# Keeping the segment-number row of the routed scatter in the constant PSUM bank beside the column iota and the shifted-key scratch

A Trainium2 kernel in Tile, reviewed for correctness before it was run.

## The reference

~~~python
import numpy as np
import jax
import jax.numpy as jnp
def _softmax(x, axis=-1):
    return jax.nn.softmax(x, axis=axis)
def _gelu(x):
    return jax.nn.gelu(x, approximate=True)
def _silu(x):
    return jax.nn.silu(x)
def _sigmoid(x):
    return jax.nn.sigmoid(x)
def _layernorm(x, axis=-1, eps=1e-05):
    m = jnp.mean(x, axis=axis, keepdims=True)
    v = jnp.var(x, axis=axis, keepdims=True)
    return (x - m) / jnp.sqrt(v + eps)
def _scatter_add(tgt, idx, src, axis=0):
    return tgt.at[idx].add(src)
def _segment_sum(src, seg, n):
    return jax.ops.segment_sum(src, seg, n)
kernel_name = 'mk_gnn_resnorm_d1_gnn_r8_859a8e'
def setup_inputs(seed: int=0):
    np.random.seed(seed)
    _w = jnp.asarray
    def _rec_inputs():
        import jax
        import jax.numpy as jnp
        _gk = jax.random.key(seed)
        x = -0.0003713 + 1 * jax.random.normal(jax.random.fold_in(_gk, 1), (12500, 128), jnp.float32)
        src = jax.random.randint(jax.random.fold_in(_gk, 2), (200000,), 0, 12500, jnp.int32)
        dst = jax.random.randint(jax.random.fold_in(_gk, 3), (200000,), 0, 12500, jnp.int32)
        _o = jnp.argsort(dst, stable=True)
        src = src[_o]
        dst = dst[_o]
        edge_type_8 = jax.random.randint(jax.random.fold_in(_gk, 12), (200000,), 0, 8, jnp.int32)
        return (x, src, dst, edge_type_8)
    x, src, dst, edge_type_8 = _rec_inputs()
    def _L0_gnn_setup():
        import jax, jax.numpy as jnp
        import numpy as np
        N_NODES = 12500
        N_EDGES = 200000
        HIDDEN = 128
        N_REL = 8
        N_BASES = 8
        N_LAYERS = 2
        def _rgcn_conv(x, src, dst, et, basis, comp, root, bias):
            W = jnp.einsum('rb,bio->rio', comp, basis)
            xw = jnp.einsum('ni,rio->nro', x, W)
            msgs = xw[src, et]
            seg = dst * N_REL + et
            summed = jax.ops.segment_sum(msgs, seg, num_segments=N_NODES * N_REL)
            cnt = jax.ops.segment_sum(jnp.ones((msgs.shape[0],), x.dtype), seg, num_segments=N_NODES * N_REL)
            mean = summed / jnp.maximum(cnt, 1.0)[:, None]
            agg = mean.reshape(N_NODES, N_REL, HIDDEN).sum(axis=1)
            return agg + x @ root + bias
        key = jax.random.key(seed)
        ks = jax.random.split(key, 8)
        x = jax.random.normal(ks[0], (N_NODES, HIDDEN), dtype=jnp.float32)
        edge_index = jax.random.randint(ks[1], (2, N_EDGES), 0, N_NODES, dtype=jnp.int64)
        edge_type = jax.random.randint(ks[2], (N_EDGES,), 0, N_REL, dtype=jnp.int64)
        s = 1.0 / np.sqrt(HIDDEN)
        basis = jax.random.normal(ks[3], (N_LAYERS, N_BASES, HIDDEN, HIDDEN), dtype=jnp.float32) * s
        comp = jax.random.normal(ks[4], (N_LAYERS, N_REL, N_BASES), dtype=jnp.float32) * (1.0 / np.sqrt(N_BASES))
        root = jax.random.normal(ks[5], (N_LAYERS, HIDDEN, HIDDEN), dtype=jnp.float32) * s
        bias = jnp.zeros((N_LAYERS, HIDDEN), dtype=jnp.float32)
        return {'x': x, 'edge_index': edge_index, 'edge_type': edge_type, 'basis': basis, 'comp': comp, 'root': root, 'bias': bias}
    _L0_gnn_all = _L0_gnn_setup()
    _L0_gnn_in = {k: v for k, v in _L0_gnn_all.items() if k in ('basis', 'comp', 'root', 'bias')}
    del _L0_gnn_all
    return {'x': x, 'src': src, 'dst': dst, 'edge_type_8': edge_type_8, 'L0_gnn_basis': _L0_gnn_in['basis'], 'L0_gnn_comp': _L0_gnn_in['comp'], 'L0_gnn_root': _L0_gnn_in['root'], 'L0_gnn_bias': _L0_gnn_in['bias']}
def reference(x, src, dst, edge_type_8, L0_gnn_basis, L0_gnn_comp, L0_gnn_root, L0_gnn_bias):
    import jax
    import jax.numpy as jnp
    def _L0_gnn_ref(x, edge_index, edge_type, basis, comp, root, bias):
        import jax, jax.numpy as jnp
        import numpy as np
        N_NODES = 12500
        N_EDGES = 200000
        HIDDEN = 128
        N_REL = 8
        N_BASES = 8
        N_LAYERS = 2
        def _rgcn_conv(x, src, dst, et, basis, comp, root, bias):
            W = jnp.einsum('rb,bio->rio', comp, basis)
            xw = jnp.einsum('ni,rio->nro', x, W)
            msgs = xw[src, et]
            seg = dst * N_REL + et
            summed = jax.ops.segment_sum(msgs, seg, num_segments=N_NODES * N_REL)
            cnt = jax.ops.segment_sum(jnp.ones((msgs.shape[0],), x.dtype), seg, num_segments=N_NODES * N_REL)
            mean = summed / jnp.maximum(cnt, 1.0)[:, None]
            agg = mean.reshape(N_NODES, N_REL, HIDDEN).sum(axis=1)
            return agg + x @ root + bias
        src, dst = (edge_index[0], edge_index[1])
        h = x
        for l in range(N_LAYERS):
            h_new = _rgcn_conv(h, src, dst, edge_type, basis[l], comp[l], root[l], bias[l])
            h_new = jax.nn.relu(h_new)
            h = h_new + h
        return h
    edge_index = jnp.stack([src, dst])
    x = _layernorm(x + _L0_gnn_ref(x, edge_index, edge_type_8, L0_gnn_basis, L0_gnn_comp, L0_gnn_root, L0_gnn_bias), axis=-1)
    return x
_drawn_inputs = setup_inputs
def setup_inputs(seed=0):
    import zlib
    import numpy as np
    out = dict(_drawn_inputs(seed))
    spreads = {'L0_gnn_bias': (0.0, 0.1)}
    factors = {}
    for name, (base, spread) in spreads.items():
        noise = np.random.default_rng([zlib.crc32(name.encode()), seed]).standard_normal(out[name].shape)
        drawn = base * np.exp(spread * noise) if base else spread * noise
        out[name] = jnp.asarray(drawn.astype(out[name].dtype))
    for name, factor in factors.items():
        out[name] = (out[name] * factor).astype(out[name].dtype)
    return out
~~~

## The kernel before

This version passed the check below.

Parts that the change does not touch are left out, as marked.

~~~python
from contextlib import ExitStack
import concourse.bass as bass
import concourse.tile as tile
from concourse import mybir
from concourse.masks import make_identity
from concourse._compat import with_exitstack
F32 = mybir.dt.float32
F16 = mybir.dt.float16
I32 = mybir.dt.int32
BF16 = mybir.dt.bfloat16
AF = mybir.ActivationFunctionType
ALU = mybir.AluOpType
AX = mybir.AxisListType
PSUM = bass.MemoryType.PSUM
DRAM = bass.MemoryType.DRAM
P_MAX = 128
@with_exitstack
def general_path(
    ctx: ExitStack,
    tc: tile.TileContext,
    x: bass.AP,
    src: bass.AP,
# ... lines 23 to 29 left out
):
    nc = tc.nc
    P = 128
    N, D = x.shape
    E = src.shape[0]
    L, NB = basis.shape[0], basis.shape[1]
    R = comp.shape[1]
    NT = (N + P - 1) // P
    G = 4
    NACC = 2
    T = -(-E // (P * G)) * G
    NG = T // G
    FULL = E // T
    TAIL = E - FULL * T
    ROWS = NT * P * R
    SPARE = N * R + R
    assert SPARE + P <= ROWS and D == P and FULL == P - 1 and R * NT <= 1024
    const = ctx.enter_context(tc.tile_pool(name="g_const", bufs=1))
    dram = ctx.enter_context(tc.tile_pool(name="g_dram", bufs=1, space=DRAM))
    src_i = const.tile([P, T], I32, name="src_i")
    key_f = const.tile([P, T], F32, name="key_f")
    lo_h = const.tile([P, T], F16, name="lo_h")
    hk_f = const.tile([P, T], F32, name="hk_f")
    pad0 = 96
    with tc.tile_pool(name="g_edges", bufs=1) as ep:
        dst_i = ep.tile([P, T], I32, name="dst_i")
        et_i = ep.tile([P, T], I32, name="et_i")
# ... lines 57 to 61 left out
        ia = ep.tile([P, T], I32, name="ia")
        fa = ep.tile([P, T], F32, name="fa")
        etf = ep.tile([P, T], F32, name="etf")
# ... lines 65 to 69 left out
        ib = ep.tile([P, T], I32, name="ib")
        fb = ep.tile([P, T], F32, name="fb")
# ... lines 72 to 74 left out
    ident = const.tile([P, P], F32, name="ident")
    make_identity(nc, ident)
    jmp = const.tile([P, P], I32, name="jmp")
    nc.gpsimd.iota(jmp, pattern=[[1, P]], base=0, channel_multiplier=-1)
    earlier = const.tile([P, P], F32, name="earlier")
    nc.vector.tensor_scalar(earlier, jmp, 0.0, None, op0=ALU.is_lt)
    lo_io = const.tile([P, P], F16, name="lo_io")
    nc.gpsimd.iota(lo_io, pattern=[[1, P]], base=0, channel_multiplier=0,
                   allow_small_or_imprecise_dtypes=True)
    hk_io = const.tile([P, NT * R], F16, name="hk_io")
    nc.gpsimd.iota(hk_io, pattern=[[1, NT * R]], base=0, channel_multiplier=0,
                   allow_small_or_imprecise_dtypes=True)
    spare = const.tile([P, 1], F32, name="spare")
    nc.gpsimd.iota(spare, pattern=[[0, 1]], base=SPARE, channel_multiplier=1,
                   allow_small_or_imprecise_dtypes=True)
    eps = const.tile([P, 1], F32, name="eps")
    nc.vector.memset(eps, 1e-5)
    FREE = ROWS * D // P
    ZC = FREE // 14
    accs = [[dram.tile([ROWS, D], F32, name=f"acc{l}_{i}") for i in range(NACC)] for l in range(L)]
    h1_d = dram.tile([N, D], F32, name="h1_d")
# ... lines 96 to 100 left out
    w_sb = const.tile([P, L, R + 1, D], F32, name="w_sb")
    bias_sb = const.tile([P, L, D], F32, name="bias_sb")
    x_sb = const.tile([P, NT, D], F32, name="x_sb")
    h1_sb = const.tile([P, NT, D], F32, name="h1_sb")
    inv = const.tile([P, NT * R], F32, name="inv")
    idx = const.tile([P, T], I32, name="idx")
    def weights():
        with tc.tile_pool(name="g_wload", bufs=1) as wp:
            comp_sb = wp.tile([P, L * R * NB], F32, name="comp_sb")
# ... lines 110 to 113 left out
            for l in range(L):
                b_sb = wp.tile([P, NB, D], F32, name="b_sb")
# ... lines 116 to 125 left out
        NF = N // P
# ... lines 127 to 131 left out
    def edges(l, table, cnt):
        AHEAD = 3
        with ExitStack() as es:
            gp = es.enter_context(tc.tile_pool(name=f"g_gp{l}", bufs=AHEAD + 2))
            wk = es.enter_context(tc.tile_pool(name=f"g_wk{l}", bufs=2))
            pk_p = es.enter_context(tc.tile_pool(name=f"g_pk{l}", bufs=3, space=PSUM))
            pa_p = es.enter_context(tc.tile_pool(name=f"g_pa{l}", bufs=3, space=PSUM))
            rows = {}
            def gather(g):
                rows[g] = gp.tile([P, G, D], F32, name="rows")
# ... lines 142 to 148 left out
            for g in range(NG):
                ts = slice(g * G, (g + 1) * G)
                pk = pk_p.tile([P, G, P], F32, name="pk")
# ... lines 152 to 154 left out
                same = wk.tile([P, G, P], F32, name="same", bufs=3)
                nc.vector.tensor_tensor(same, pk, key_f[:, ts].unsqueeze(2).to_broadcast([P, G, P]),
                                        op=ALU.is_equal)
                if l == 0:
                    dup = wk.tile([P, G, P], F32, name="dup")
                    nc.vector.tensor_tensor(dup, same, earlier[:, None, :].to_broadcast([P, G, P]),
                                            op=ALU.mult)
                    n_dup = wk.tile([P, G], F32, name="n_dup")
                    nc.vector.tensor_reduce(n_dup, dup, axis=AX.X, op=ALU.max)
                    off = wk.tile([P, G], F32, name="off")
# ... lines 165 to 167 left out
                    lo1 = wk.tile([P, G, P], F16, name="lo1")
# ... lines 169 to 171 left out
                    hk1 = wk.tile([P, G, NT * R], F16, name="hk1")
# ... lines 173 to 182 left out
                pa = pa_p.tile([P, G, D], F32, name="pa")
                for j in range(G):
                    nc.tensor.matmul(pa[:, j, :], same[:, j, :], xg[:, j, :], start=True, stop=True)
                sums = gp.tile([P, G, D], F32, name="sums")
# ... lines 187 to 195 left out
    def nodes(l, h_sb):
        last = l == L - 1
        with ExitStack() as es:
            sp = es.enter_context(tc.tile_pool(name=f"g_sp{l}", bufs=2))
            wk = es.enter_context(tc.tile_pool(name=f"g_nw{l}", bufs=2))
            pt_p = es.enter_context(tc.tile_pool(name=f"g_pt{l}", bufs=2, space=PSUM))
            po_p = es.enter_context(tc.tile_pool(name=f"g_po{l}", bufs=2, space=PSUM))
            for nt in range(NT):
# ... lines 204 to 206 left out
                for i in range(NACC):
                    si = sp.tile([P, R * D], F32, name=f"s{i}")
# ... lines 209 to 211 left out
                diag = wk.tile([P, R, P], F32, name="diag")
# ... lines 213 to 215 left out
                mT = wk.tile([P, R + 1, P], F32, name="mT")
                for r0 in range(0, R + 1, 4):
                    r1 = min(r0 + 4, R + 1)
                    pt = pt_p.tile([P, 4, P], F32, name=f"pt{r0}", bufs=2)
# ... lines 220 to 227 left out
                po = po_p.tile([P, D], F32, name="po")
                for r in range(R + 1):
                    nc.tensor.matmul(po[:n], mT[:, r, :n], w_sb[:, l, r, :], start=(r == 0), stop=(r == R))
                y = wk.tile([P, D], F32, name="y")
                nc.vector.tensor_add(y[:n], po[:n], bias_sb[:n, l, :])
                h_new = wk.tile([P, D], F32, name="h_new") if last else h1_sb[:, nt, :]
# ... lines 234 to 238 left out
                v = wk.tile([P, D], F32, name="v")
                nc.vector.tensor_add(v[:n], h_new[:n], x_sb[:n, nt, :])
                st = wk.tile([P, nc.vector.BN_STATS_DIM], F32, name="st")
                nc.vector.bn_stats(st[:n], v[:n])
                mv = wk.tile([P, nc.vector.BN_AGGR_DIM], F32, name="mv")
                nc.vector.bn_aggr(mv[:n], st[:n])
                rs = wk.tile([P, 1], F32, name="rs")
                nc.scalar.activation(rs[:n], mv[:n, 1:2], AF.Sqrt, bias=eps[:n])
                nc.vector.reciprocal(rs[:n], rs[:n])
                o = wk.tile([P, D], F32, name="o")
                nc.vector.tensor_scalar(o[:n], v[:n], mv[:n, 0:1], rs[:n], op0=ALU.subtract, op1=ALU.mult)
                nc.scalar.dma_start(out[n0:n0 + n, :], o[:n])
    with tc.tile_pool(name="g_cntp", bufs=1, space=PSUM) as cp:
        cnt = cp.tile([P, 2, 512], F32, name="cnt")
        with tc.tile_pool(name="g_zp", bufs=1) as zp:
            zeros = zp.tile([P, ZC], F32, name="zeros")
# ... lines 255 to 266 left out
class Plan:
    def __init__(self, tc, lanes):
        nc = tc.nc
        self.engines = {"PE": nc.tensor, "ACT": nc.scalar, "DVE": nc.vector, "POOL": nc.gpsimd, "SP": nc.sync}
        self.sems = {e: tc.alloc_semaphore(f"s_{e}") for e in self.engines}
        self.lanes = {}
        for kind, n in lanes.items():
            for i in range(n):
                self.sems[kind, i] = tc.alloc_semaphore(f"s_{kind}{i}")
# ... lines 276 to 364 left out
class Ring:
    def __init__(self, pool, n, shape, dtype, name):
        self.name, self.at = name, 0
        self.tiles = n if pool is None else [pool.tile(shape, dtype, name=f"{name}{i}") for i in range(n)]
    def take(self):
        i = self.at
        self.at = (i + 1) % len(self.tiles)
        return self.tiles[i], (self.name, i)
@with_exitstack
def ordered_path(
# ... lines 375 to 386 left out
):
    nc = tc.nc
    P = 128
    N, D = x.shape
    E = src.shape[0]
    L, NB = basis.shape[0], basis.shape[1]
    R = comp.shape[1]
    NT = (N + P - 1) // P
    K = P // R
    T = -(-E // P)
    LAST = E - (T - 1) * P
    B = -(-T // P)
    BF = T // P
    TL = T - BF * P
    Q = 8
    NQ = -(-T // Q)
    G = 8
    NG = -(-T // G)
    GB = P // G
    HALO = 48
    C = P + 2 * HALO
    W = P + HALO
    S4 = 4
    AHEAD = 5
    CLOSE = 2
    LATE = 6
    H = R // 2
    S = 8
    GN = P * S
    NX = -(-N // GN)
    HA = 24
    FIRST = 10
    TABLE = 50
    SOLO = 50
    FLAG = 100
    SOON = 16
    DONE = NT - 4
    FULL = NQ - 4
    BT = 4
    CAP = 32
    NW = 40
    GU = P // CAP
    NGH = -(-NT // 2)
    NTL = -(-NGH // GU)
    NGR = NTL * GU
    TU = 4
    SEG = R * NW
    BR = 2
    WHOLE = [[(b, v, GU) for v in range(u, u + TU)] for b in range(BR) for u in range(0, NTL - 1, TU)]
    REST = [(b, NTL - 1, NGH - (NTL - 1) * GU) for b in range(BR)]
    STEPS = WHOLE[:len(WHOLE) // 2] + [REST] + WHOLE[len(WHOLE) // 2:]
    NU = len(STEPS)
    EVERY = 4
    TURN = 4
    LATER = NT - 6
    FROM = 1
    ROUTED = list(range(FROM + 10 * EVERY // NU + 2, 192, EVERY))
    NR = len(ROUTED)
    SORT = 96
# ... lines 446 to 448 left out
    const = ctx.enter_context(tc.tile_pool(name="const", bufs=1))
    dram = ctx.enter_context(tc.tile_pool(name="dram", bufs=1, space=DRAM))
    psum = ctx.enter_context(tc.tile_pool(name="psum", bufs=1, space=PSUM))
    def keep(shape, dtype, name):
        return const.tile(shape, dtype, name=name)
    y_d = dram.tile([N * R, D], F32, name="y_d")
    w_d = dram.tile([L, R * D, D], F32, name="w_d")
    idx = keep([P, B * P], I32, "idx")
    idy = keep([P, B * P], I32, "idy")
    kr = keep([P, B * P], F32, "kr")
    w = keep([P, B * P], F32, "w")
# ... lines 460 to 465 left out
    ident = keep([P, P], F32, "ident")
    id_h = keep([P, P], F16, "id_h")
    jmp = keep([P, P], I32, "jmp")
    iota_f = keep([P, 2 * P], F32, "iota_f")
    part = keep([P, 1], I32, "part")
    over = {}
    at = HA * P
    def early(n, dtype, name, cells):
# ... lines 474 to 476 left out
        return lambda arena: arena[:, over[name][0]:over[name][1]].bitcast(dtype)
    eq_f = [early(S4 * 4 * C // 2, F16, f"eq{i}", [("eq", i, s) for s in range(S4)]) for i in range(2)]
    low_f = early(4 * C, I32, "low", ["low"])
    key_f = early(4 * C // 2, F16, "key", ["key"])
    b_f = early(L * NB * D, F32, "b_sb", [("b_sb", l) for l in range(L)])
    src_f = early(B * P, I32, "src_i", [("src", b) for b in range(B)] + [("src", BF, 1), ("pad", "src")])
    tu_f = [early(4 * P, F32, f"tu{i}", [("tu", i)] + [("tu", i, b) for b in range(4)]) for i in range(3)]
    dx_f = early(B * C, I32, "dx", [("dx", b) for b in range(B)] + [("dx", 0, n) for n in (1, 2, 3)]
                 + [("dx", BF, 1), ("pad", "dx")])
    ex_f = early(B * C, I32, "ex", [("ex", b) for b in range(B)] + [("ex", 0, n) for n in (1, 2, 3)]
                 + [("ex", BF, 1), ("pad", "ex")])
    arena = keep([P, max(at, NT * P)], F32, "arena")
# ... lines 489 to 513 left out
    NV = NR * Q
# ... lines 515 to 532 left out
    small = {n: keep([P, 1], t, n) for n, t in (
        ("nb_i", I32), ("nb_n", F32), ("p_in", I32), ("p_inf", F32), ("p_g", I32), ("p_gf", F32),
        ("p_r", I32), ("p_rf", F32), ("p_b", I32), ("p_bf", F32))}
    pick = keep([P, NB + K], F32, "pick")
    mix = keep([P, L * R], F32, "mix")
    mixer = keep([P, L * R, K], F32, "mixer")
    sel = keep([P, G, K], F32, "sel")
    spread = keep([P, B, GB], F32, "spread")
    rows_r = Ring(const, AHEAD + 2, [P, Q, D], F32, "rows")
    dm_t = keep([P, 2, Q * 2 * P], F32, "dm")
    sT_r = Ring(const, 2, [P, R, G, K], F32, "sT")
    pl_r = Ring(const, 3, [P, 2 * P], F32, "pl")
    ys_r = Ring(const, 4, [P, D], F32, "ys")
    carry_r = Ring(const, 2, [P, P], F32, "carry")
    id_k = keep([P, P], F32, "id_k")
    id_r = keep([P, P], F32, "id_r")
    nfirst = keep([P, B], F32, "nfirst")
    yr_r = Ring(const, 2, [P, R, D], F32, "y_row")
    xg_r = Ring(const, 2, [P, S, D], F32, "x_g")
    wide_r = Ring(const, 2, [P, GN], F32, "wide")
    st_r = Ring(const, 2, [P, S, nc.vector.BN_STATS_DIM + nc.vector.BN_AGGR_DIM + 1], F32, "st")
    bank = psum.tile([P, 4 * P], I32, name="cols")
    cols = bank[:, :P].bitcast(F16)
    key_p = bank[:, P:P + 2 * W].bitcast(F16).rearrange("p (b c) -> p b c", b=4)
    s_b = [(psum.tile([P, 4, P], F32, name=f"s{i}"), ("ps", i)) for i in range(2)]
    y_full = (psum.tile([P, 4, P], F32, name="y"), ("py", 0))
    y_b = [(y_full[0][:, 0, :], y_full[1])]
    po_b = [(psum.tile([P, 4, P], F32, name=f"po{i}"), ("po", i)) for i in range(2)]
    pt_b = (psum.tile([P, 4, P], F32, name="pt"), ("pt", 0))
    ct_b = (psum.tile([P, 4, P], F32, name="ct"), ("ct", 0))
    y_b.append((ct_b[0][:, 0, :], ct_b[1]))
    fails = keep([P, B + 6], F32, "fails")
    fix = keep([P, 3], F32, "fix")
    fix_i = keep([P, 1], I32, "fix_i")
    real = keep([P, B], F32, "real")
    part_f = keep([P, 1], F32, "part_f")
    span = keep([P, B], F32, "span")
    lsp = keep([P, 2], F32, "lsp")
    off = keep([P, B], F32, "off")
# ... lines 572 to 598 left out
    paused, pauses = tc.alloc_semaphore("s_pause"), [0]
# ... lines 600 to 659 left out
    def mixers():
        for op, val, a, f in ((ALU.logical_shift_right, 4, "p_b", "p_bf"), (ALU.bitwise_and, K - 1, "p_r", "p_rf")):
            vec(lambda op=op, val=val, a=a: nc.vector.tensor_single_scalar(small[a], part, val, op=op), ["part"], [a])
            vec(lambda a=a, f=f: nc.vector.tensor_copy(small[f], small[a]), [a], [f])
        vec(lambda: nc.vector.tensor_scalar(pick[:, :NB], iota_f[:, :NB], small["p_bf"], None, op0=ALU.is_equal),
            ["iota", "p_bf"], ["pick0"])
        vec(lambda: nc.vector.tensor_scalar(pick[:, NB:NB + K], iota_f[:, :K], small["p_rf"], None, op0=ALU.is_equal),
            ["iota", "p_rf"], ["pick1"])
        c3 = comp_sb.rearrange("p (m b) -> p m b", b=NB)
        vec(lambda: nc.vector.tensor_tensor(c3, c3, pick[:, None, :NB].to_broadcast([P, L * R, NB]), op=ALU.mult),
# ... lines 670 to 674 left out
    def weights(l, banks):
        o, oc = yr_r.tiles[l], ("y_row", l)
        of = o.rearrange("p r d -> p (r d)")
        for h in range(2):
# ... lines 679 to 702 left out
    def start():
# ... lines 704 to 706 left out
        load(src_i[:, 0, :], rows(src, 0, P, 0, P), [], [("src", 0)], "ACT")
        pool(lambda: nc.gpsimd.iota(jmp, pattern=[[1, P]], base=0, channel_multiplier=-1), [], ["jmp"])
        pool(lambda: nc.gpsimd.iota(part, pattern=[[0, 1]], base=0, channel_multiplier=1), [], ["part"])
        pool(lambda: nc.gpsimd.iota(iota_f, pattern=[[1, 2 * P]], base=0, channel_multiplier=0,
                                    allow_small_or_imprecise_dtypes=True), [], ["iota"])
        pool(lambda: nc.gpsimd.iota(dx[:, BF, :], pattern=[[1, C]], base=N - (TL - 1) * P - HALO - LAST,
                                    channel_multiplier=P), [], [("pad", "dx")])
        vec(lambda: nc.vector.memset(dx[0:1, 0, :HALO], -1), [], [("dx", 0)])
# ... lines 715 to 773 left out
    def counts(i, alone=False):
# ... lines 775 to 783 left out
        vec(lambda: nc.vector.tensor_single_scalar(low[:, :nb], dx[:, bs], 255, op=ALU.bitwise_and), dxc, ["low"])
        vec(in_turn([lambda b=b: nc.vector.scalar_tensor_tensor(key[:, b], low[:, b], float(R), ex[:, b0 + b],
                                                                op0=ALU.mult, op1=ALU.add) for b in range(nb)]),
            exc + ["low"], ["key"])
        vec(lambda: nc.vector.tensor_copy(bank[:, P:P + nb * W // 2].rearrange("p (b c) -> p b c", b=nb),
                                          key[:, :nb, :W].bitcast(I32)), ["key"], ["keyp"])
        yield
        for s0 in range(1, HALO, S4):
            ss = range(s0, min(s0 + S4, HALO))
            eq, ec = eqs.take()
            for s in ss:
                one = (lambda s=s, eq=eq, s0=s0: nc.vector.tensor_tensor(
                    eq[:, s - s0, :nb, HALO - s:HALO + P], key_p[:, :nb, HALO - s:HALO + P],
                    key[:, :nb, HALO:HALO + P + s], op=ALU.is_equal), ["key", "keyp"], [ec + (s - s0,)])
                if alone:
# ... lines 799 to 833 left out
        for b in range(b0, b1):
            vec(lambda b=b: nc.vector.tensor_scalar(nr[:, b - b0], dx[:, b, main], small["nb_n"],
                                                    float(-b * P * G), op0=ALU.subtract, op1=ALU.add),
                dxc + ["nb_n"], [nc_ + (b - b0,)])
        pt, pc = pt_b
# ... lines 839 to 846 left out
    def where():
        dxc = ends("dx", 0, B) + [("dx", 0, n) for n in (1, 2, 3)] + [("pad", "dx")]
        vec(lambda: nc.vector.tensor_copy(first, dx[:, :, HALO]), dxc, ["first"])
        for op, val, a, f in ((ALU.bitwise_and, G - 1, "p_in", "p_inf"), (ALU.logical_shift_right, 3, "p_g", "p_gf")):
            vec(lambda op=op, val=val, a=a: nc.vector.tensor_single_scalar(small[a], part, val, op=op), ["part"], [a])
            vec(lambda a=a, f=f: nc.vector.tensor_copy(small[f], small[a]), [a], [f])
        vec(lambda: nc.vector.tensor_scalar(sel, iota_f[:, :G].unsqueeze(2).to_broadcast([P, G, K]), small["p_inf"],
                                            None, op0=ALU.is_equal), ["iota", "p_inf"], ["sel"])
        vec(lambda: nc.vector.tensor_scalar(mine, iota_f[:, :GB], small["p_gf"], None, op0=ALU.is_equal),
# ... lines 856 to 1169 left out
    def finish(l, k, apart=False):
        n = rows_of(k)
        def first_step():
# ... lines 1173 to 1178 left out
            if k >= 0:
                t, c = carry.pop(k)
                emits.append(lambda: nc.vector.tensor_add(a[:, :n], a[:, :n], t[:, :n]))
                reads.append(c)
            if k + 1 < NT and not apart:
                nt, ncell = carry[k + 1] = carry_r.take()
                emits.append(lambda: nc.vector.tensor_scalar(nt, a[:, P:], bias_t[:, l:l + 1], None, op0=ALU.add))
                cells.append(ncell)
# ... lines 1187 to 1204 left out
        def carry_step():
            if k + 1 < NT:
                a, ac = acc[k]
                nt, ncell = carry[k + 1] = carry_r.take()
                vec(lambda: nc.vector.tensor_scalar(nt, a[:, P:], bias_t[:, l:l + 1], None, op0=ALU.add),
                    [ac, ("bias_t", l)], [ncell])
# ... lines 1211 to 1241 left out
    tri, every, zero_at = (b[0] for b in (tri_b, one_b, zero_b))
    tri, every = tri.bitcast(F16), every.bitcast(F16)
    grp = grp_b[0].rearrange("p (n k) -> p n k", k=Q)
    val = val_b[0].bitcast(F16).rearrange("p (n k v) -> p n k v", k=Q, v=3)
    rank = rank_b[0].rearrange("p (n k) -> p n k", k=Q)
    ta, tb = (b[0].rearrange("p (n k) -> p n k", k=Q) for b in (ta_b, tb_b))
    ti = ta_b[0].bitcast(I32).rearrange("p (n k) -> p n k", k=Q)
    pos2 = spread.rearrange("p b g -> p (b g)")[:, :NR]
    pair = keep([P, 4], F32, "pair")
    at_n, node_p = pair[:, :2], pair[:, 2:]
    lo_d = dram.tile([NR, BR, NGR * CAP], F16, name="lo_d")
    sc_d = dram.tile([NR, 2, BR, NGR * CAP], F32, name="sc_d")
# ... lines 1254 to 1256 left out
    def values():
# ... lines 1258 to 1270 left out
        for c in range(2):
            vec(lambda c=c: nc.vector.tensor_scalar(node_p[:, c:c + 1], part_f, float(1 + c * P), None, op0=ALU.add),
                ["part_f"], ["node"])
        yield
# ... lines 1275 to 1280 left out
        vec(lambda: nc.vector.tensor_single_scalar(i1, a, R - 1, op=ALU.bitwise_and), ids, [ta_b[1]])
        yield vec(lambda: nc.vector.tensor_scalar(i2, i1, float(NW), None, op0=ALU.mult), [ta_b[1]], [tb_b[1]])
        n4 = of_routed(near).rearrange("p n (b k) -> p n b k", k=BT)
        f0 = pt[:, 0, :2 * NR].rearrange("p (n b) -> p n b", b=2)
# ... lines 1285 to 1289 left out
        vec(lambda: nc.vector.tensor_tensor(local, n4, f0.unsqueeze(3).to_broadcast([P, NR, 2, BT]), op=ALU.subtract),
            nears + [pc], [ta_b[1]])
        vec(lambda: nc.vector.tensor_scalar(at_n[:, 1:2], part_f, float(NW), float(-NW), op0=ALU.is_ge, op1=ALU.mult),
            ["part_f"], ["at_n"])
        vec(lambda: nc.vector.tensor_tensor(at_n[:, 0:1], part_f, at_n[:, 1:2], op=ALU.add), ["part_f"], ["at_n"])
# ... lines 1295 to 1297 left out
        vec(lambda: nc.vector.tensor_reduce(at_n[:, 1:2], ta_b[0], axis=AX.X, op=ALU.max), [ta_b[1]], ["at_n"])
        vec(lambda: nc.vector.tensor_scalar(fails[:, B + 4:B + 5], at_n[:, 1:2], float(NW - 1), None, op0=ALU.is_gt),
            ["at_n"], [("fails", B + 4)])
        yield vec(lambda: nc.vector.reciprocal(ta, of_routed(w)), wts, [ta_b[1]])
        vec(lambda: nc.vector.tensor_copy(val[:, :, :, 2], ta), [ta_b[1]], [val_b[1]])
        yield
    def groups_of(j):
        o, oc = oh_b[j % 2]
        o3 = o.bitcast(F16).rearrange("p (t g) -> p t g", t=Q)
        vec(lambda: nc.vector.tensor_tensor(
            o3, cols[:, None, :NGR].to_broadcast([P, Q, NGR]), grp[:, j, :].unsqueeze(2).to_broadcast([P, Q, NGR]),
            op=ALU.is_equal), ["cols", grp_b[1]], [oc])
    def earlier_of(j):
        o, oc = oh_b[j % 2]
        o4 = o.bitcast(F16).rearrange("p (b t g) -> p b t g", b=2, t=BT)
        b, bc = ct_b
        c4 = b.rearrange("p t d -> p (t d)")[:, :Q * NGR].rearrange("p (b t g) -> p b t g", b=2, t=BT)
# ... lines 1315 to 1320 left out
    def ranks_of(j):
        (o, oc), (vv, vc), (jt, jc), (ct, cc) = oh_b[j % 2], v_b[j % 2], j_b, count_b
        b, bc = ct_b
        o3 = o.bitcast(F16).rearrange("p (t g) -> p t g", t=Q)
        c3 = ct.rearrange("p (t g) -> p t g", t=Q)
        b3 = b.rearrange("p t d -> p (t d)")[:, :Q * NGR].rearrange("p (t g) -> p t g", t=Q)
        j3 = jt.bitcast(F16).rearrange("p (t c) -> p t c", t=Q)
        v4 = vv.bitcast(F16).rearrange("p (t v c) -> p t v c", t=Q, v=3)
        vec(lambda: nc.vector.tensor_tensor(c3, b3, o3, op=ALU.mult), [bc, oc], [cc])
        vec(lambda: nc.vector.tensor_reduce(rank[:, j, :], c3, axis=AX.X, op=ALU.add), [cc], [rank_b[1] + (j,)])
        vec(lambda: nc.vector.tensor_tensor(
            j3, cols[:, None, :CAP].to_broadcast([P, Q, CAP]), rank[:, j, :].unsqueeze(2).to_broadcast([P, Q, CAP]),
            op=ALU.is_equal), ["cols", rank_b[1] + (j,)], [jc])
        vec(lambda: nc.vector.tensor_tensor(
            v4, j3[:, :, None, :].to_broadcast([P, Q, 3, CAP]), val[:, j].unsqueeze(3).to_broadcast([P, Q, 3, CAP]),
            op=ALU.mult), [jc, val_b[1]], [vc])
    def slots_of(j):
        (o, oc), (vv, vc) = oh_b[j % 2], v_b[j % 2]
        o3 = o.bitcast(F16).rearrange("p (t g) -> p t g", t=Q)
        v3 = vv.bitcast(F16).rearrange("p (t c) -> p t c", t=Q)
        b, bc = y_full
        r = b.rearrange("p t d -> p (t d)")[:NGR, 2 * P:2 * P + 6 * CAP].rearrange("p (b c) -> p b c", b=2)
# ... lines 1343 to 1348 left out
        def take(copy=copy):
            (lo, lc), (sc, sc_c) = lo_b[j % 2], sc_b[j % 2]
            r4 = r.rearrange("p b (v c) -> p b v c", v=3)
            l3 = lo.bitcast(F16)[:NGR].rearrange("p (b c) -> p b c", b=2)
            s4 = sc[:NGR].rearrange("p (b v c) -> p b v c", b=2, v=2)
            copy(l3, r4[:, :, 0, :], [bc], [lc])
# ... lines 1355 to 1361 left out
    def check_ranks():
        vec(lambda: nc.vector.tensor_reduce(at_n[:, 1:2], rank_b[0], axis=AX.X, op=ALU.max),
            [rank_b[1]] + [rank_b[1] + (j,) for j in range(NR)], ["at_n"])
        vec(lambda: nc.vector.tensor_scalar(fails[:, B + 5:B + 6], at_n[:, 1:2], float(CAP - 1), None, op0=ALU.is_gt),
            ["at_n"], [("fails", B + 5)])
    sT_all = [t.rearrange("p r g k -> p (r g k)") for t in sT_r.tiles]
    yr_all = [t.rearrange("p r d -> p (r d)") for t in yr_r.tiles]
    HC = TU * P
    homes = {"idx": idx.bitcast(F32), "kr": kr, "sT0": sT_all[0], "sT1": sT_all[1], "yr0": yr_all[0], "yr1": yr_all[1],
             "iota": iota_f, "dm": dm_t.rearrange("p b c -> p (b c)")}
    homes_c = {"idx": [("idx", b) for b in range(B)] + [("idx0", 0), ("idx0", Q // 2)],
               "kr": [("kr", b) for b in range(B)], "sT0": [("sT", 0, h) for h in range(2)],
               "sT1": [("sT", 1, h) for h in range(2)], "yr0": [("y_row", 0, h) for h in range(2)],
               "yr1": [("y_row", 1, h) for h in range(2)], "iota": ["iota"], "dm": [("dm", i) for i in range(4)]}
    taken = {n: 0 for n in homes}
    old = {}
    def home(where, n, *cell):
        a = taken[where]
        taken[where] += n
        assert taken[where] <= homes[where].shape[1], where
        old[cell] = homes_c[where]
        return homes[where][:, a:a + n], cell
    def spare(n, *cell):
        old[cell] = room_c + [rank_b[1] + (x,) for x in range(NR)]
        return later_on(n), cell
    bits_b = [spare(BR * NTL * P // 2, "bits", i) for i in range(2)]
    slot_b = [spare(SEG, "slot", i) for i in range(8)]
    hot_b = [home("dm", 2 * HC, "hot", i) for i in range(3)]
    rows_b = [home(("sT1", "sT1", "idx")[i], HC, "picked", i) for i in range(3)]
    sum_b = [home(("yr0", "yr1")[i], R * BR * NW, "sum", i) for i in range(2)]
    segs_b = home("yr1", SEG // 2, "segs")
    rows2_b = [home("dm", P, "rows2", i) for i in range(2)]
    dm2_t = [home("sT0", Q * 2 * K, "dm2", i) for i in range(3)]
    pl2_t = [(t, ("pl2", i)) for i, t in enumerate(pl_r.tiles)] + [home("iota", 2 * P, "pl2", 3)]
    for i in range(3):
        old["pl2", i] = [("pl", i)]
    dm2_r = Ring(None, [t.rearrange("p (i c) -> p i c", i=Q) for t, _ in dm2_t], None, None, "dm2")
    pl2_r = Ring(None, [t for t, _ in pl2_t], None, None, "pl2")
    dm_home_c = [c for c in old if old[c] == homes_c["dm"]]
    dms2 = {}
    segs = segs_b[0].bitcast(F16)
    segw_b = [(t, ("segw", i)) for i, t in enumerate((comp_sb, sel.rearrange("p g k -> p (g k)")))]
    hb_b = [(t, ("hb", i)) for i, t in enumerate((id_k, id_r, jmp.bitcast(F32)))]
    old.update({("segw", i): ["comp", "sel"] for i in range(2)})
    old.update({("hb", i): ["id_k", "id_r", "jmp"] for i in range(3)})
    touched = set()
    def new(cell):
        if cell in touched:
            return [cell]
        touched.add(cell)
        return [cell] + old[cell]
    hb, turned_back = {}, set()
    misc = po_b[1]
    def turn_rows(j0, b, bc):
        j1 = min(j0 + TURN, NT)
        def first_step():
# ... lines 1418 to 1438 left out
    def open_block(k):
        n = rows_of(k)
        t, c = hb_b[k % 3]
        if k not in turned_back:
            copy(t[:, :n], hT[:, k * P:k * P + n], [("h", k)], new(c))
        else:
            b, bc = misc
            pe(lambda: nc.tensor.transpose(b[:, 0, :n], hT[:n, k * P:(k + 1) * P], ident[:n, :n]),
               [("h", k), "ident"], [bc])
            plan.mark("PE")
            copy(t[:, :n], b[:, 0, :n], [bc], new(c))
        plan.mark("ACT")
        hb[k] = t, c
    def spread_of(a):
        return bass.AP(tensor=a.tensor, offset=a.offset, ap=[[0, P], *a.ap])
    def fetch(i):
        if i >= NR:
            return
        t, c = bits_b[i % 2]
        load(t.bitcast(F16), spread_of(lo_d[i].rearrange("b c -> (b c)")), [("lo_d", i)], new(c))
    def fetch_rows(i):
        if i >= NR:
            return
        t, c = rows2_b[i % 2]
        load(t[:2 * BR * NTL], sc_d[i].rearrange("v b (k c) -> (v b k) c", c=P), [("sc_d", i, v) for v in range(2)],
             new(c))
    def compare(t):
        i, u = t // NU, t % NU
# ... lines 1467 to 1470 left out
        (o, oc), (b, bc) = hot_b[t % 3], bits_b[i % 2]
        b3 = b.bitcast(F16).rearrange("p (b n) -> p b n", b=BR)
        if m == GU:
            n, a = HC, b3[:, b0, v0 * P:v0 * P + HC]
# ... lines 1475 to 1478 left out
        vec(in_turn([lambda c=c: nc.vector.tensor_scalar(outs[c], a, node_p[:, c:c + 1], None, op0=ALU.is_equal)
                     for c in range(2)]), [bc, "node"], new(oc))
        plan.mark("DVE")
    def slot_at(i, b, v):
        return slot_b[(i * BR * NTL + order[b, v]) % len(slot_b)]
    order = {}
    for at_u in STEPS:
        for b, v, _ in at_u:
            order[b, v] = len(order)
    def slots_in(t):
        i, u = t // NU, t % NU
        sg, sgc = segw_b[i % 2]
        for b, v, m in STEPS[u]:
            o, oc = slot_at(i, b, v)
            n, x = m * CAP, b * NTL + v
            vec(lambda o=o, n=n, x=x: nc.vector.tensor_scalar(
                o[:n], segs[:n], sg[:n, x:x + 1], sg[:n, BR * NTL + x:BR * NTL + x + 1], op0=ALU.is_equal,
                op1=ALU.mult), [segs_b[1], sgc], new(oc))
        plan.mark("DVE")
    def unit_rows(i):
        (sg, sgc), (rt, rtc) = segw_b[i % 2], rows2_b[i % 2]
        b, bc = misc
        n = BR * NTL
        yf = b.rearrange("p t d -> p (t d)")
        pe(lambda: nc.tensor.transpose(yf[:, :2 * n], rt[:2 * n], ident[:2 * n, :2 * n]), [rtc, "ident"], [bc])
        plan.mark("PE")
        vec(lambda: nc.vector.tensor_copy(sg[:, :n], yf[:, :n]), [bc], new(sgc))
        vec(lambda: nc.vector.tensor_scalar(sg[:, n:2 * n], yf[:, n:2 * n], 1.0, None, op0=ALU.max), [bc], [sgc])
        vec(lambda: nc.vector.reciprocal(sg[:, n:2 * n], sg[:, n:2 * n]), [], [sgc])
        plan.mark("DVE")
    def pick_rows(t):
        i, u = t // NU, t % NU
        (o, oc), (g, gc) = hot_b[t % 3], rows_b[t % 3]
# ... lines 1512 to 1526 left out
        n, m = len(at_u), at_u[0][2] * CAP
        copy(g[:m, :n * P], b[:m, :n, :].rearrange("p t d -> p (t d)"), [bc], new(gc))
        plan.mark("ACT")
    seg_b = [y_full, po_b[0]]
    def add_up(t):
# ... lines 1532 to 1534 left out
        def emit():
            for x, (b, v, m) in enumerate(at_u):
                o, n = slot_at(i, b, v)[0], m * CAP
                z = order[b, v]
                last = nc.tensor.matmul(seg_b[b][0].rearrange("p t d -> p (t d)")[:, :SEG], g[:n, x * P:(x + 1) * P],
                                        o[:n], start=z in (0, NTL), stop=z in (NTL - 1, BR * NTL - 1))
            return last
# ... lines 1542 to 1544 left out
        for k in range(BR):
            if u == (NU // 2, NU - 1)[k]:
                t_s, sc = sum_b[i % 2]
                t4 = t_s.rearrange("p (r b n) -> p r b n", r=R, b=BR)
                b, bc = seg_b[k]
                copy(t4[:, :, k, :], b.rearrange("p t d -> p (t d)")[:, :SEG].rearrange("p (r n) -> p r n", r=R), [bc],
                     new(sc + (k,)))
                plan.mark("ACT")
    for i in range(2):
# ... lines 1554 to 1585 left out
        steps_of.setdefault(FROM + t * EVERY // NU, []).append(t)
    def route(q, n):
        for t in steps_of.get(q, [])[n:n + 1 if n < 2 else None]:
            route_step(t)
    def slot_numbers():
        ki = idx
        cells = [("kr", b) for b in range(B)]
        ic = homes_c["idx"]
        vec(lambda: nc.vector.tensor_copy(ki, kr), cells, ic)
        vec(lambda: nc.vector.tensor_single_scalar(ki, ki, K - 1, op=ALU.bitwise_and), [], ic)
        vec(lambda: nc.vector.tensor_copy(kr, ki), ic, cells + ["rel"])
        odd = kr.rearrange("p (t b) -> p t b", b=2)[:, :, 1]
        vec(lambda: nc.vector.tensor_scalar(odd, odd, float(K), None, op0=ALU.add), cells, ["rel"])
        plan.mark("DVE")
    def begin_routes():
        vec(lambda: nc.vector.tensor_copy(segs[:, :2 * P], cols), ["cols"], new(segs_b[1]))
        vec(lambda: nc.vector.tensor_scalar(segs[:, 2 * P:], cols[:, :SEG - 2 * P], float(2 * P), None, op0=ALU.add),
            ["cols"], [segs_b[1]])
        fetch_rows(0)
        for i in range(2):
            fetch(i)
    def slot_sums(q):
        t, c = rows_g.pop((1, q))
        d, dc = dms2.pop(q)
        b, bc = ct_b
        m0 = b[:, 3, :]
        def emit():
            for i in range(Q):
                last = nc.tensor.matmul(m0[i // 2 * 2 * K:(i // 2 + 1) * 2 * K, :], d[:, i, :], t[:, i, :],
                                        start=i % 2 == 0, stop=i % 2 == 1)
            return last
        pe(emit, [c + (0,), c + (1,), dc], [bc, ("done", 1)])
        plan.mark("PE")
# ... lines 1619 to 1643 left out
    def add_rows(q, k, opens, last, between_last=None):
# ... lines 1645 to 1665 left out
        elif q == NQ - 1:
            m = rows_of(k)
            assert opens and last and k == NT - 1
            ct, cc = carry.pop(k)
            for i in range(n):
                if i == n - 1:
# ... lines 1672 to 1690 left out
    def last_norm(i):
# ... lines 1692 to 1697 left out
        A, M = nc.vector.BN_STATS_DIM, nc.vector.BN_AGGR_DIM
# ... lines 1699 to 1714 left out
    def norm(n):
# ... lines 1716 to 1719 left out
        A, M = nc.vector.BN_STATS_DIM, nc.vector.BN_AGGR_DIM
# ... lines 1721 to 1773 left out
    start()
    sources(0, 1)
    vec(lambda: nc.vector.tensor_copy(id_h, ident), ["ident"], ["id_h"])
    vec(lambda: nc.vector.tensor_scalar(id_k, ident, float(K), None, op0=ALU.mult), ["ident"], ["id_k"])
    vec(lambda: nc.vector.tensor_scalar(id_r, ident, float(R), None, op0=ALU.mult), ["ident"], ["id_r"])
    vec(lambda: nc.vector.memset(eps, 1e-5), [], ["eps"])
    vec(lambda: nc.vector.memset(ones, 1.0), [], ["ones"])
    vec(lambda: nc.vector.tensor_single_scalar(small["nb_i"], part, G, op=ALU.add), ["part"], ["nb_i"])
    vec(lambda: nc.vector.tensor_single_scalar(small["nb_i"], small["nb_i"], 4, op=ALU.logical_shift_right), [], ["nb_i"])
    vec(lambda: nc.vector.tensor_copy(small["nb_n"], small["nb_i"]), ["nb_i"], ["nb_n"])
    vec(lambda: nc.vector.tensor_scalar(small["nb_n"], small["nb_n"], float(P), float(-P), op0=ALU.mult, op1=ALU.add),
        [], ["nb_n"])
    cols_h = carry_r.tiles[0].bitcast(F16)
    vec(lambda: nc.vector.tensor_copy(cols_h, iota_f), ["iota"], [("carry", 0)])
    vec(lambda: nc.vector.tensor_copy(bank[:, :P], cols_h.bitcast(I32)), [("carry", 0)], ["cols"])
    for q in range(AHEAD):
        gather(0, q)
    load_x(0)
    run(counts(0, True), 99)
    sources(*groups[1])
    for h in range(S // 4):
        for step in turn_x(0, h):
            step()
    load_x(1)
    onehot(0, 0)
    mixers()
    weights(0, po_b)
    onehot(0, 1)
    def prep():
        for i in range(1, len(groups)):
            if i + 1 < len(groups):
# ... lines 1805 to 2066 left out
):
    nc = tc.nc
    flag = ctx.enter_context(tc.tile_pool(name="flag", bufs=1))
    bad = flag.tile([1, 1], I32, name="bad")
# ... lines 2071 to 2082 left out
_INS = ["x", "src", "dst", "edge_type_8", "L0_gnn_basis", "L0_gnn_comp", "L0_gnn_root", "L0_gnn_bias"]
_OUTS = [((12500, 128), "float32")]
def kernel(**inputs):
# ... lines 2086 to 2092 left out
    for name in _INS:
        a = _np.ascontiguousarray(inputs[name])
        arrays[f"in_{name}_dram"] = a
        args.append(nc.dram_tensor(f"in_{name}_dram", a.shape, _mybir.dt.from_np(a.dtype), kind="ExternalInput").ap())
    for i, (shape, dtype) in enumerate(_OUTS):
        dt = _mybir.dt.from_np(_np.dtype(dtype))
        args.append(nc.dram_tensor(f"out_{i}_dram", shape, dt, kind="ExternalOutput").ap())
# ... lines 2100 to 2105 left out
~~~

## The change

The routed one-hot step compares each edge slot with a row of 320 segment numbers, which used to be built late in a borrowed piece of the `yr1` arena. This version keeps that row in PSUM for the whole kernel. The first 256 numbers are the existing `cols` iota, and 64 more are appended once at start-up through `carry_r.tiles[1]`. The key scratch is placed behind the longer row in the same bank, so `begin_routes` loses two VectorE instructions and an SBUF home is freed.

~~~diff
--- before.py
+++ after.py
@@ -551,10 +551,11 @@
     xg_r = Ring(const, 2, [P, S, D], F32, "x_g")
     wide_r = Ring(const, 2, [P, GN], F32, "wide")
     st_r = Ring(const, 2, [P, S, nc.vector.BN_STATS_DIM + nc.vector.BN_AGGR_DIM + 1], F32, "st")
     bank = psum.tile([P, 4 * P], I32, name="cols")
-    cols = bank[:, :P].bitcast(F16)
-    key_p = bank[:, P:P + 2 * W].bitcast(F16).rearrange("p (b c) -> p b c", b=4)
+    segs = bank[:, :SEG // 2].bitcast(F16)
+    cols = segs[:, :2 * P]
+    key_p = bank[:, SEG // 2:SEG // 2 + 2 * W].bitcast(F16).rearrange("p (b c) -> p b c", b=4)
     s_b = [(psum.tile([P, 4, P], F32, name=f"s{i}"), ("ps", i)) for i in range(2)]
     y_full = (psum.tile([P, 4, P], F32, name="y"), ("py", 0))
     y_b = [(y_full[0][:, 0, :], y_full[1])]
     po_b = [(psum.tile([P, 4, P], F32, name=f"po{i}"), ("po", i)) for i in range(2)]
@@ -1388,9 +1389,8 @@
     slot_b = [spare(SEG, "slot", i) for i in range(8)]
     hot_b = [home("dm", 2 * HC, "hot", i) for i in range(3)]
     rows_b = [home(("sT1", "sT1", "idx")[i], HC, "picked", i) for i in range(3)]
     sum_b = [home(("yr0", "yr1")[i], R * BR * NW, "sum", i) for i in range(2)]
-    segs_b = home("yr1", SEG // 2, "segs")
     rows2_b = [home("dm", P, "rows2", i) for i in range(2)]
     dm2_t = [home("sT0", Q * 2 * K, "dm2", i) for i in range(3)]
     pl2_t = [(t, ("pl2", i)) for i, t in enumerate(pl_r.tiles)] + [home("iota", 2 * P, "pl2", 3)]
     for i in range(3):
@@ -1398,9 +1398,8 @@
     dm2_r = Ring(None, [t.rearrange("p (i c) -> p i c", i=Q) for t, _ in dm2_t], None, None, "dm2")
     pl2_r = Ring(None, [t for t, _ in pl2_t], None, None, "pl2")
     dm_home_c = [c for c in old if old[c] == homes_c["dm"]]
     dms2 = {}
-    segs = segs_b[0].bitcast(F16)
     segw_b = [(t, ("segw", i)) for i, t in enumerate((comp_sb, sel.rearrange("p g k -> p (g k)")))]
     hb_b = [(t, ("hb", i)) for i, t in enumerate((id_k, id_r, jmp.bitcast(F32)))]
     old.update({("segw", i): ["comp", "sel"] for i in range(2)})
     old.update({("hb", i): ["id_k", "id_r", "jmp"] for i in range(3)})
@@ -1492,9 +1491,9 @@
             o, oc = slot_at(i, b, v)
             n, x = m * CAP, b * NTL + v
             vec(lambda o=o, n=n, x=x: nc.vector.tensor_scalar(
                 o[:n], segs[:n], sg[:n, x:x + 1], sg[:n, BR * NTL + x:BR * NTL + x + 1], op0=ALU.is_equal,
-                op1=ALU.mult), [segs_b[1], sgc], new(oc))
+                op1=ALU.mult), ["cols", sgc], new(oc))
         plan.mark("DVE")
     def unit_rows(i):
         (sg, sgc), (rt, rtc) = segw_b[i % 2], rows2_b[i % 2]
         b, bc = misc
@@ -1597,11 +1596,8 @@
         odd = kr.rearrange("p (t b) -> p t b", b=2)[:, :, 1]
         vec(lambda: nc.vector.tensor_scalar(odd, odd, float(K), None, op0=ALU.add), cells, ["rel"])
         plan.mark("DVE")
     def begin_routes():
-        vec(lambda: nc.vector.tensor_copy(segs[:, :2 * P], cols), ["cols"], new(segs_b[1]))
-        vec(lambda: nc.vector.tensor_scalar(segs[:, 2 * P:], cols[:, :SEG - 2 * P], float(2 * P), None, op0=ALU.add),
-            ["cols"], [segs_b[1]])
         fetch_rows(0)
         for i in range(2):
             fetch(i)
     def slot_sums(q):
@@ -1785,8 +1781,12 @@
         [], ["nb_n"])
     cols_h = carry_r.tiles[0].bitcast(F16)
     vec(lambda: nc.vector.tensor_copy(cols_h, iota_f), ["iota"], [("carry", 0)])
     vec(lambda: nc.vector.tensor_copy(bank[:, :P], cols_h.bitcast(I32)), [("carry", 0)], ["cols"])
+    more_h = carry_r.tiles[1].bitcast(F16)[:, :SEG - 2 * P]
+    vec(lambda: nc.vector.tensor_scalar(more_h, iota_f[:, :SEG - 2 * P], float(2 * P), None, op0=ALU.add), ["iota"],
+        [("carry", 1)])
+    vec(lambda: nc.vector.tensor_copy(bank[:, P:SEG // 2], more_h.bitcast(I32)), [("carry", 1)], ["cols"])
     for q in range(AHEAD):
         gather(0, q)
     load_x(0)
     run(counts(0, True), 99)
~~~

## The check

The check is the build for the chip, then a run in the instruction-level simulator with its race detector on. The run must end, and the outputs must be finite and agree with the reference within bounds. The ways it can end:

A. it passes
B. a data race: two accesses to the same memory (SBUF, PSUM or DRAM) that nothing orders, a PSUM bank conflict among them
C. a semaphore race: a wait that different increments can meet, or an increment or clear that is not ordered with a wait and can change what the wait sees
D. deadlock or hang: instructions wait on each other for ever, whether the build finds the cycle, the simulator stops, or the run times out
E. NaN or inf turns up in an output or on the way
F. wrong values: finite, but they differ from the reference by more than the check allows
G. a read of memory that was never written or still holds another tile's data, or an access out of bounds
H. the build refuses the kernel: no space, an operand or instruction that the hardware rules do not allow, or a check of the builder such as low-precision accumulation
I. the chip stops the program with an error

## The review, before the run

**Bank layout.** `bank` is [128, 512] I32, one 2 KiB PSUM bank. SEG = R*NW = 8*40 = 320, so `segs` takes words 0..159 and `cols` words 0..127. W = P + HALO = 176, so `key_p` takes 2*W = 352 words, now 160..511. The new views fill the bank exactly, so there is no overflow and no space problem.

**Least trusted place: the writer of `key_p`.** The view moved from word 128 to word 160. Its only visible producer, in `counts`, did not move:

`nc.vector.tensor_copy(bank[:, P:P + nb * W // 2].rearrange(...), key[:, :nb, :W].bitcast(I32))`

No diff hunk touches that line. It still writes from word P = 128, while the compare reads `key_p[:, :nb, HALO - s:HALO + P]` from word 160. The two are 32 words, or 64 F16 columns, apart.

*Reads past the written part.*
- For nb = 1, which `sources(0, 1)` suggests for group 0, words 128..215 are written and the block slot read is 160..247. Words 216..247 have no writer yet.
- For nb = 4, words 128..479 are written and the reads extend to 511. Words 480..511 never get a writer.
- The simulator holds NaN in such words. The consumer is `op=ALU.is_equal`, which gives 0 for NaN, so the NaN is swallowed unless the simulator checks operands on read.

*Wrong comparison.* `key_p[b, c]` now returns the flat key element b*176 + c + 64.
- The compare for distance s should match key[c] with key[c+s]. It now matches key[c+64] with key[c+s], for s = 1..47. The true distance is 17..63 instead of 1..47.
- Edges are sorted by dst with about 16 per node and 8 relations, so equal keys normally lie within about 16 positions. Nearly all matches vanish.
- The per-(dst, relation) counts collapse toward 1, and the mean becomes close to a sum. LayerNorm does not hide that.

*The new constants are overwritten.* The start-up copy into `bank[:, P:SEG // 2]` fills words 128..159 before `run(counts(0, True), 99)`. Each key copy then overwrites those words.
- `slots_in` compares `segs[:n]` with segment ids, so entries 256..319 hold stale keys in 0..2047.
- Segments 256..319 cover part of relation 6 and all of relation 7. They are lost or misplaced in the routed layer.

**Ordering.**
- The visible bank writers and readers are all VectorE, so no cross-engine bank conflict appears.
- The overlap of cells "cols" and "keyp" on words 128..159 is hidden from the plan's bookkeeping. The key copy still depends on "key", which VectorE produces after the constant copy, so VectorE's order covers that write-after-write.
- `slots_in` runs long after the counts. A race report is unlikely.

**Checked and found sound.**
- `more_h` is 64 F16 values in `carry_r.tiles[1]` (256 F16 wide). Its I32 view is 32 words, matching `bank[:, 128:160]`.
- PSUM writes go through I32. The Trainium skill's PSUM page requires 4-byte dtypes for VectorE writes and allows F16 reads, so the new `segs` operand is legal.
- `slots_in` has one PSUM tensor and SBUF pointer scalars. The same page's limit of one PSUM tensor input holds there and in the key compare.
- Values up to 319 and keys up to 2047 are exact in F16.
- The `carry` cells are declared for the staging write and read.
- Dropping `segs_b` only frees 160 words of `yr1`. `sum_b[1]` still claims its own cell through `new`.
- No semaphore or loop count changes by hand, so a hang is unlikely.

**How it shows.** The first bad access is the first equality compare in `counts(0, True)`. If the simulator rejects the unwritten words there, it stops on an uninitialised read or a NaN. If it only supplies NaN, `is_equal` turns it into finite zeros and the run ends with wrong means. The visible `fails` writes test segment and rank overflow, not these counts, so a rescue by `general_path` looks unlikely.

Chances: A 3%, B 4%, C 1%, D 1%, E 15%, F 45%, G 28%, H 2%, I 1%.

Forecast: F

## The result

The version read memory that it had not written, or went out of bounds.

~~~text
RuntimeError: Attempt to read data for psum tensor cols_134 (id: 1) accessed memory that's partially uninitialized
~~~

## The repair

A later version passed the same check. Against the failing version:

~~~diff
--- before.py
+++ after.py
@@ -780,19 +780,19 @@
         exc = ends("ex", b0, b1) + ([("ex", 0, n) for n in (1, 2, 3)] if b0 == 0 else [])
         if b1 == B:
             dxc.append(("pad", "dx"))
             exc.append(("pad", "ex"))
         ct, cc = ct_b
         vec(lambda: nc.vector.tensor_single_scalar(low[:, :nb], dx[:, bs], 255, op=ALU.bitwise_and), dxc, ["low"])
         vec(in_turn([lambda b=b: nc.vector.scalar_tensor_tensor(key[:, b], low[:, b], float(R), ex[:, b0 + b],
                                                                 op0=ALU.mult, op1=ALU.add) for b in range(nb)]),
             exc + ["low"], ["key"])
-        vec(lambda: nc.vector.tensor_copy(bank[:, P:P + nb * W // 2].rearrange("p (b c) -> p b c", b=nb),
+        vec(lambda: nc.vector.tensor_copy(bank[:, SEG // 2:SEG // 2 + nb * W // 2].rearrange("p (b c) -> p b c", b=nb),
                                           key[:, :nb, :W].bitcast(I32)), ["key"], ["keyp"])
         yield
         for s0 in range(1, HALO, S4):
             ss = range(s0, min(s0 + S4, HALO))
             eq, ec = eqs.take()
             for s in ss:
                 one = (lambda s=s, eq=eq, s0=s0: nc.vector.tensor_tensor(
                     eq[:, s - s0, :nb, HALO - s:HALO + P], key_p[:, :nb, HALO - s:HALO + P],
                     key[:, :nb, HALO:HALO + P + s], op=ALU.is_equal), ["key", "keyp"], [ec + (s - s0,)])
~~~

## Why

**The fault.** The change moved a view of a PSUM bank and left the producer at the old place. `key_p` went from `bank[:, P:P + 2 * W]` to `bank[:, SEG // 2:SEG // 2 + 2 * W]`. The copy in `counts` that fills it still wrote

`bank[:, P:P + nb * W // 2].rearrange("p (b c) -> p b c", b=nb)`

**The arithmetic.** P = 128, SEG = R * NW = 8 * 40 = 320, so SEG // 2 = 160. W = P + HALO = 176, so one block is 88 I32 words.

- The copy writes words 128 to 127 + 88·nb.
- The compare reads `key_p[:, :nb, HALO - s:HALO + P]`. Its last block ends at F16 column 175, which is word 159 + 88·nb.
- The last 32 words of the read therefore lie past the last written word, whatever nb is. For nb = 1 they are words 216 to 247; for nb = 4 they are words 480 to 511.

**Order of events.** The two start-up copies write words 0 to 127 and 128 to 159. Then `run(counts(0, True), 99)` runs. Its key copy writes from word 128, and the first equality compare follows. Every s from 1 to 47 ends at the same column, so whichever compare runs first covers both written words and words with no visible writer.

The tool says "partially uninitialized", and it names the tensor declared as `name="cols"`, which is this bank. The other visible reads, `cols` and `segs[:n]`, stay within words 0 to 159, which the start-up copies cover.

**What lay behind the stop (not run).** In the part that was written, `key_p` is shifted by 64 F16 columns. The compare for distance s would match key[c+64] with key[c+s]. The same copy overwrites words 128 to 159, the new segment numbers 256 to 319, with keys. `slots_in` would later read those as segment numbers.

**The repair.** One line changes: the copy's destination becomes `bank[:, SEG // 2:SEG // 2 + nb * W // 2]`.

- It now writes words 160 to 159 + 88·nb, exactly the blocks that `key_p[:, :nb]` names, so the unwritten tail is gone.
- The shift of 64 columns is gone.
- No visible line writes words 128 to 159 after start-up any more.

This cures the fault. It adds no memset that would only have quieted the read check. The repaired version passed the same check.

**What has nothing to do with it.** The repair leaves the rest of the change as it was: `more_h` staged through `carry_r.tiles[1]`, the copy into `bank[:, P:SEG // 2]`, the removal of `segs_b`, the "cols" dependency in `slots_in` and the shorter `begin_routes`.

**Not settled.** The message names neither an instruction nor an address. The value of nb in the first call is in lines left out above, though the 32-word gap does not depend on it. How the wrong counts would have shown in the output was never run, nor whether some left-out test would have raised a flag for them.

## On a chip

It would do harm on a chip as well. By the code, the counts would compare keys at the wrong distance and the segment numbers 256 to 319 would be overwritten, so the ordered path would compute wrong means; whether a left-out flag would catch that is not shown. The Trainium skill's PSUM page says nothing resets PSUM data within a process, so by that page the unwritten words would hold zeros or an earlier kernel's data, and nothing shown would stop the read.

## The review in hindsight

The review found the cause. It quoted the copy in `counts` that had not moved, worked out the 32-word gap for nb = 1 and nb = 4, and named the first equality compare as the first bad access. It chose F, at 45% against 28% for G.

The step that went wrong is this: "The consumer is `op=ALU.is_equal`, which gives 0 for NaN, so the NaN is swallowed unless the simulator checks operands on read." The review treated the unwritten words as a question of what the compare makes of NaN. It left the check on the read itself as a side case. The message shows that a read of partly unwritten words is itself refused, whatever the compare would make of them.

The order of events in the code pointed to G. The read of words with no visible writer is in the first `counts` call at start-up. Wrong means can show only when the outputs are compared at the end of the run. Of two consequences of one fault, the one that comes earlier is the first failure, provided something checks it.

The findings on the shifted compare and the overwritten segment numbers follow from the arithmetic, but no run reached them. The clearances of `more_h`, the bank size and the dropped `segs_b` agree with the repaired version, which keeps all of them and passed.

## What to carry to other kernels

When a change moves a view of a shared buffer, list every line that addresses the same bytes through the base tensor with its own offsets, and recompute both ends of each write and each read. Here the view was moved in one place while a producer spelled out `bank[:, P:...]` by hand. When one misplaced write leaves both unwritten words under a VectorE read and wrong values later, expect this simulator to stop at the read, even if the consuming operation might have hidden the contents.
